# A change to a kernel

A Trainium2 kernel in raw Bass. Each change is traced through the code before it is run; then its result is given, and at the end why.

## The inputs

From the reference program:

~~~python
kernel_name = 'mk_xattn_ffn_d1_seqx_r8_d1c038'
~~~

The reference program's inputs, by name, type and shape:

~~~text
x: float32 [8, 256, 256]
ctx_2048: float32 [8, 1601, 256]
itok_BxS_0_1023: int32 [8, 256]
L0_xattn_W_kvc: float32 [256, 64]
L0_xattn_W_dq: float32 [256, 96]
L0_xattn_W_uq: float32 [96, 2048]
L0_xattn_W_qr: float32 [96, 1024]
L0_xattn_W_uk: float32 [64, 2048]
L0_xattn_W_kr: float32 [64, 64]
L0_xattn_W_uv: float32 [64, 2048]
L0_xattn_W_o: float32 [2048, 256]
L0_ffn_gate_w: float32 [256, 8]
L0_ffn_gate_b: float32 [8]
L0_ffn_expert_w: float32 [8, 256, 256]
L0_ffn_expert_b: float32 [8, 256]
~~~

## The kernel

This version passes the check below. Parts that the changes do not touch are left out, as marked.

~~~python
from contextlib import ExitStack
import numpy as np
import concourse.bass as bass
from concourse import mybir
F32 = mybir.dt.float32
F32R = mybir.dt.float32r
BF16 = mybir.dt.bfloat16
I32 = mybir.dt.int32
ALU = mybir.AluOpType
ACT = mybir.ActivationFunctionType
AX = mybir.AxisListType
P = 128
B, L, D = 8, 256, 256
LK = 1601
H, HD = 16, 128
KVC, QC, R = 64, 96, 64
LOOKBACK = 8
NE, O = 8, 256
# ... lines 19 to 21 left out
DC = D // P
TPB = L // P
TILES = B * TPB
HG = 4
GPT = H // HG
GROUPS = TILES * GPT
SLOTS = TPB * GPT
# ... lines 29 to 35 stand in the diff
NOWHERE = 8192.0
RANKS = D + 2 * NE
def kernel_program(nc, x, ctx_t, itok, w_kvc, w_dq, w_uq_t, w_qr, w_uk_t, w_kr, w_uv_t, w_o,
                   gate_w, gate_b, expert_w, expert_b, rope, w_kvc_t, out):
    with ExitStack() as ctx:
        def sb(name, shape, dt=F32):
            return ctx.enter_context(nc.sbuf_tensor(name, shape, dt))
        def sem(name):
            return ctx.enter_context(nc.semaphore(name))
        slots = nc.dram_tensor("slots", (NE * CAP, ROW), F32)
        halves = nc.dram_tensor("halves", (2 * NS * P, D), F32)
        psum = ctx.enter_context(nc.psum_tensor("psum", [P, 8 * 512], F32))
        bank = [psum[:, 512 * i:512 * i + 512] for i in range(8)]
        x_all = sb("x_all", [P, TILES, D])
# ... lines 50 to 52 left out
        we_hi, we_lo = sb("we_hi", [P, DC, NE * O], F32R), sb("we_lo", [P, DC, NE * O], F32R)
# ... lines 54 to 61 stand in the diff
        wcat = sb("wcat", [P, DC, P])
# ... lines 63 to 78 left out
        def S(name):
            if name not in block_sems:
                block_sems[name] = sem(name)
            return block_sems[name]
# ... lines 83 to 91 left out
        xT_hi = [sb(f"xT_hi{i}", [P, DC, P], F32R) for i in range(2)]
        xT_lo = [sb(f"xT_lo{i}", [P, DC, P], F32R) for i in range(2)]
# ... lines 94 to 101 stand in the diff
        ctxT = tmp("ctxT", [P, DC, B, P])
        wkvcT = tmp("wkvcT", [KVC, D])
        wuqT = tmp("wuqT", [P, H, QC])
        wukT = tmp("wukT", [P, H, KVC])
        wqr = tmp("wqr", [QC, H, R])
# ... lines 107 to 113 stand in the diff
        table_probe = tmp("table_probe", [P, 1])
# ... lines 115 to 121 stand in the diff
        veps_all = tmp("veps_all", [P, TILES])
# ... lines 123 to 129 stand in the diff
        X_PARTS = [slice(0, TPB), slice(TPB, 6), slice(6, 11), slice(11, TILES)]
        def norm_stats(dve, ts):
            for t in range(ts.start, ts.stop):
                dve.bn_stats(st_all[:, t, :], x_all[:, t, :]).then_inc(S("st_done"), 1)
# ... lines 134 to 141 left out
        def _(sp):
            def load_x(i):
                ts = X_PARTS[i]
# ... lines 145 to 186 left out
        def _(pool):
            pool.memset(half_neg[:], -0.5).then_inc(S("half_set"), 1)
            pool.memset(ident[:], 0.0).then_inc(S("ident_zero"), 1)
            pool.iota(kidx_i[:], [[1, P]], base=0, channel_multiplier=0).then_inc(S("iota_done"), 1)
            pool.wait_ge(S("ident_zero"), 1)
# ... lines 192 to 198 stand in the diff
            pool.dma_start(wg[:], gate_w.rearrange("(c p) n -> p c n", p=P)).then_inc(S("ld_eb_wg"), 16)
            pool.wait_ge(S("half_set"), 1)
            pool.wait_ge(S("veps_done"), 1)
            pool.tensor_tensor(rstd_all[:, 0:TPB], veps_all[:, 0:TPB], half_neg[:, 0:TPB], ALU.pow).then_inc(S("rstd_done"), 1)
            pool.dma_start(eb[:], expert_b.rearrange("e (a n) -> (e a) n", n=P)).then_inc(S("ld_eb_wg"), 16)
            pool.wait_ge(S("veps_done"), 2)
            ts = X_PARTS[1]
# ... lines 206 to 223 left out
        def _(dve):
# ... lines 225 to 263 left out
            dve.tensor_scalar(flag[:], bank[5][0:1, 0:1], float(P), None, ALU.is_ge).then_inc(S("flag_done"), 1)
            dve.wait_ge(S("ld_x1"), 16)
            norm_stats(dve, X_PARTS[1])
# ... lines 267 to 281 stand in the diff
                dve.wait_ge(S("wq_hi_done"), i + 1)
                dve.tensor_tensor(wq_lo[:, 8 * i:8 * i + 8, 0:KVC],
                                  bank[4 + i][0:QC, :].rearrange("p (h n) -> p h n", h=8),
                                  wq_hi[:, 8 * i:8 * i + 8, 0:KVC].bitcast(F32), ALU.subtract).then_inc(S("wq_lo_done"), 1)
# ... lines 286 to 326 left out
        def gb(name, shape, dt=F32):
            return general_mem.enter_context(nc.sbuf_tensor(name, shape, dt))
# ... lines 329 to 339 left out
        o_l = gb("o_l", [P, H * KVC])
# ... lines 341 to 346 stand in the diff
        qT = [sb(f"qT{i}", [P, HG, P]) for i in range(2)]
# ... lines 348 to 353 left out
        oT_hi = [sb(f"oT_hi{i}", [P, 2, P], F32R) for i in range(2)]
# ... lines 355 to 366 stand in the diff
        passed, weighed = sb("passed", [P, NJ, NE - 1]), sb("weighed", [P, NJ, NE - 1])
# ... lines 368 to 374 stand in the diff
        general_names = [
# ... lines 376 to 380 left out
        names = ["q_done", "qT_done", "s_done", "pT_done", "pv_done", "y_done", "xT_done", "gate_done", "e_done",
                 "nope_copied", "qT_sb", "exp_done", "pT_sb", "oT_hi_done", "xT_hi_done", "relu_done",
                 "rope_parts", "score_max", "recip_done", "oT_lo_done", "x2_done",
# ... lines 384 to 396 stand in the diff
            if not isinstance(n, int) or n > 0:
                eng.wait_ge(m[name], n)
# ... lines 399 to 462 left out
        def we_high(act, n):
            c, cols = expert_piece(n)
# ... lines 465 to 467 left out
        def we_low(pool, n):
            c, cols = expert_piece(n)
# ... lines 470 to 472 left out
        FOLDS, EXPERT_PIECES = PAIRS // 2, DC * NE // 2
# ... lines 474 to 484 stand in the diff
            return isinstance(i, int) and i >= FIRST_JOB_SLOT
        def x2_of(tile):
            return x_all[:, bass.ds(tile, 1), :].rearrange("p a d -> p (a d)")
# ... lines 488 to 495 left out
        def mm3(pe, out_ap, l_hi, l_lo, r_hi, r_lo, start=True, stop=True):
            pe.matmul(out_ap, l_hi, r_hi, start=start, stop=False)
            pe.matmul(out_ap, l_hi, r_lo, start=False, stop=False)
            return pe.matmul(out_ap, l_lo, r_hi, start=False, stop=stop)
# ... lines 500 to 508 left out
        def tiles(eng, batch_steps, tile_steps):
            with eng.Fori(0, B) as b:
                batch_steps(b)
                for j in range(TPB):
                    tile_steps(b, j, TPB * b + j)
# ... lines 514 to 520 stand in the diff
            sp.dma_start(rope_l[:], rope.rearrange("(c p) (a n) -> p c a n", p=P, a=2)).then_inc(m["g_rope_ld"], 16)
# ... lines 522 to 535 left out
        def general_pe(pe):
            for n in range(FOLDS):
                fold_o(pe, n)
            for n in range(1, B):
                x_turn(pe, n)
# ... lines 541 to 547 stand in the diff
                    for c in range(DC):
                        mm = pe.matmul(bank[n][0:KVC, 0:w], wkvc[:, c, :], ctx_l[:, c, at:at + w], start=(c == 0), stop=(c == DC - 1))
                mm.then_inc(m["g_kvT_mm"], 1)
                pe.wait_ge(m["g_kvT_sb"], 4 * (b + 1))
                for k, _ in CHUNKS:
                    at = KVC * (k % 8)
# ... lines 554 to 563 left out
            def tile(b, j, t):
# ... lines 565 to 602 left out
                for c in range(DC):
                    mm = gate_product(pe, c, 0, B_X)
# ... lines 605 to 611 stand in the diff
# ... lines 612 to 614 left out
        def general_act(act):
# ... lines 616 to 628 left out
            def tile(b, j, t):
# ... lines 630 to 646 left out
                for e in range(NE):
                    act.wait_ge(m["g_acc"], NE * t + e)
                    act.activation(eout[0][:, 0, :], bank[e // 2][:, O * (e % 2):O * (e % 2) + O], ACT.Relu,
                                   scale=gates[0][:, e:e + 1]).then_inc(m["g_relu"], 1)
            tiles(act, batch, tile)
        def general_pool(pool):
            for i in (2, 3):
# ... lines 654 to 660 stand in the diff
            pool.iota(le_l[:].bitcast(I32), [[1, LP]], base=0, channel_multiplier=0).then_inc(m["g_const"], 1)
# ... lines 662 to 665 left out
        def general_dve(dve, carry_wait, top_two):
# ... lines 667 to 671 left out
            for n in range(1, B):
# ... lines 673 to 679 stand in the diff
# ... lines 680 to 704 left out
            def tile(b, j, t):
# ... lines 706 to 767 left out
                for e in range(NE):
# ... lines 769 to 773 left out
                    dve.tensor_tensor(acc[0][:], x2_g[:] if e == 0 else acc[0][:], eout[0][:, 0, :], ALU.add
                                      ).then_inc(m["g_acc"], 1)
# ... lines 776 to 810 stand in the diff
                if g == 1 and live(t - 2, TILES):
# ... lines 812 to 851 left out
                if g == 0 and live(t - 2, TILES):
# ... lines 853 to 857 left out
# ... lines 858 to 863 stand in the diff
# ... lines 864 to 886 left out
                if live(i - 2, GROUPS):
# ... lines 888 to 895 left out
# ... lines 896 to 921 stand in the diff
        def _(act):
            def exps(i, r, half):
                for h in range(2 * half, 2 * half + 2):
# ... lines 925 to 941 stand in the diff
                if isinstance(i, int) and i == 0:
# ... lines 943 to 951 left out
                if live(i - 2, GROUPS):
                    at_least(act, "pT_done", i - 1)
                    at_least(act, "pv_done", i - 3)
                    act.copy(pT[r][:], B_PT[:, :].rearrange("p (h n) -> p h n", h=HG)).then_inc(m["pT_sb"], 1)
                if g == 0 and live(t - 2, TILES):
# ... lines 957 to 962 stand in the diff
                    at_least(act, "qT_done", i)
                    act.copy(q_sb[1 - r][:, :, 0:KVC],
                             B_Q[:, :].rearrange("p (h n) -> p h n", h=HG)[:, :, 0:KVC]).then_inc(m["nope_copied"], 1)
# ... lines 966 to 977 left out
                if live(i - 2, GROUPS):
# ... lines 979 to 1004 stand in the diff
        def _(pool):
            def slot(b, k):
# ... lines 1007 to 1021 left out
                        pool.tensor_tensor(rstd2[:], veps2[:], half_neg[:, 0:1], ALU.pow).then_inc(m["rstd2_done"], 1)
# ... lines 1023 to 1030 left out
                    pool.tensor_tensor(rstd2[:], veps2[:], half_neg[:, 0:1], ALU.pow).then_inc(m["rstd2_done"], 1)
# ... lines 1032 to 1051 left out
                if g == 2 and live(tq, TILES):
                    at_least(pool, "mask_step", 4 * tq + 1)
                    pool.sem_inc(m["waits_passed"], 1)
                    pool.tensor_scalar(m_before[:], kidx[:], seg_t[:, 1:2], NEG, ALU.is_lt, ALU.mult).then_inc(m["mask_step"], 1)
                if g == 3 and live(tq, TILES):
# ... lines 1057 to 1085 stand in the diff
        def _(dve):
# ... lines 1087 to 1090 left out
            def top_two(step_sem, tile, steps=range(7), z=B_E):
                n = 6 * tile
                for step in steps:
# ... lines 1094 to 1106 left out
                    elif step == 3:
                        dve.tensor_tensor_scan(eq_cum[:], ones8[:], eq2[:], 0.0, ALU.mult, ALU.add).then_inc(m[step_sem], 1)
                    elif step == 4:
                        dve.scalar_tensor_tensor(out=eq_in[:], in0=eq_cum[:], scalar=need[:], in1=eq2[:],
# ... lines 1111 to 1117 stand in the diff
                dve.wait_ge(step, 1)
                dve.tensor_tensor(begun[:], counts[:, :].unsqueeze(2).to_broadcast([P, NE, NS]),
                                  block_at[:, :].unsqueeze(1).to_broadcast([P, NE, NS]), ALU.is_gt).then_inc(step, 1)
                dve.tensor_scalar(last_row[:], counts[:], float(-P), 0.0, ALU.add, ALU.max).then_inc(step, 1)
                dve.wait_ge(step, 3)
                dve.tensor_reduce(blocks[:], begun[:], AX.X, ALU.add).then_inc(step, 1)
                dve.tensor_tensor(last_row[:], last_row[:], region[:], ALU.add).then_inc(step, 1)
                dve.wait_ge(step, 5)
# ... lines 1126 to 1133 stand in the diff
                dve.tensor_reduce(job_expert[:], passed[:], AX.X, ALU.add)
                dve.tensor_tensor(weighed[:], passed[:], skip_rows[:, 0:NE - 1].unsqueeze(1).to_broadcast(shape),
# ... lines 1136 to 1141 stand in the diff
                dve.scalar_tensor_tensor(out=job_skip[:], in0=job_no[:], scalar=float(P), in1=job_skip[:], op0=ALU.mult,
                                         op1=ALU.add).then_inc(step, 1)
                dve.wait_ge(step, 13)
                dve.tensor_reduce(job_last[:], weighed[:], AX.X, ALU.add).then_inc(step, 1)
                dve.tensor_scalar(job_region[:], job_expert[:], float(CAP), None, ALU.mult)
                dve.tensor_scalar(job_cols[:], job_expert[:], float(O), None, ALU.mult)
                dve.wait_ge(step, 14)
                dve.scalar_tensor_tensor(out=job_row[:], in0=job_last[:], scalar=last_row[:, 0:1], in1=job_skip[:],
                                         op0=ALU.add, op1=ALU.min).then_inc(m["table_done"], 1)
                dve.wait_ge(m["table_done"], 1)
# ... lines 1152 to 1183 stand in the diff
                if live(i - 3, GROUPS):
# ... lines 1185 to 1208 left out
                    dve.tensor_copy(v_cur[:], kv.rearrange("p a n -> p (a n)")).then_inc(m["v_ready"], 1)
# ... lines 1210 to 1215 stand in the diff
                    at_least(dve, "s_done", i + 1)
# ... lines 1217 to 1263 left out
                        dve.tensor_scalar(gates[t % 2][:], gt2[:], 0.5, None, ALU.mult).then_inc(m["gates_ready"], 1)
                if g == 3 and live(t - 2, TILES) and gathered(t - 2):
# ... lines 1266 to 1277 left out
                    dve.tensor_tensor(filled[:], B_E[:, RANKS + NE:RANKS + 2 * NE], filled[:], ALU.add).then_inc(m["placed"], 1)
# ... lines 1279 to 1287 stand in the diff
            with dve.If(near == 1):
# ... lines 1289 to 1327 stand in the diff
_INS = ["x", "ctx_t", "itok", "w_kvc", "w_dq", "w_uq_t", "w_qr", "w_uk_t", "w_kr", "w_uv_t", "w_o",
        "gate_w", "gate_b", "expert_w", "expert_b", "rope", "w_kvc_t"]
def rope_table():
    half = R // 2
# ... lines 1332 to 1356 left out
~~~

## The check

Each version is built for the chip and then run in the instruction-level simulator with its race detector on. The run must end, and the outputs must be finite and agree with the reference within bounds. A version can fail by a data race, a semaphore race, a deadlock, NaN or inf, wrong values, a read of memory that it has not written, or a refusal by the build. The simulator fills memory that was never written with NaN and refuses most reads of bytes that still belong to an earlier tile. The race detector takes semaphore waits and drains, with what follows from them, as order. Queue order serves between TensorE's matmuls and transposes, except in the row-tile case below; on another engine it does not order a compute instruction's write after an earlier compute instruction's read, whatever the distance. It also counts as data races, when nothing orders them, two engines on one PSUM bank and 32-partition quadrant, reads included; two matmuls from different row tiles of one tiling mode into one bank and quadrant; and two Pool instructions in which different Q7 cores both read or both write the same 16 partitions, the cores being counted from each operand's start partition. A wait on an engine's compute instruction covers its earlier compute instructions. Most reads of SBUF or PSUM bytes last written under another tensor's name are refused, padding included.

## Change 1, to the kernel above

~~~diff
--- before.py
+++ after.py
@@ -29,7 +29,9 @@
 PAIRS = H // 2
 KCH = -(-LK // P)
 BIG = 3e38
-NS = 14
+NS = 13
+DENSE = GPT * (TILES - NS)
+RING = 8
 CAP = NS * P
 ROW = D + 2
 NJ = TPB * NS + NE - 1
@@ -54,8 +56,8 @@
         wg = sb("wg", [P, DC, NE])
         wg_hl = sb("wg_hl", [P, DC, 2, NE], F32R)
         gate_bias = sb("gate_bias", [P, NE])
-        bias3 = sb("bias3", [3, NE * O], BF16)
-        ones3 = sb("ones3", [3, P], BF16)
+        bias2 = sb("bias2", [2, NE * O], F32R)
+        ones2 = sb("ones2", [2, P], F32R)
         ident = sb("ident", [P, P])
         kidx = sb("kidx", [P, P])
         ropeq = sb("ropeq", [P, TPB, 2, R])
@@ -94,8 +96,8 @@
         logit, top8, need = sb("logit", [P, NE]), sb("top8", [P, NE]), sb("need", [P, 1])
         eq2, eq_cum, eq_in, gt2 = sb("eq2", [P, NE]), sb("eq_cum", [P, NE]), sb("eq_in", [P, NE]), sb("gt2", [P, NE])
         gates = [sb(f"gates{i}", [P, NE]) for i in range(2)]
-        eout = [sb(f"eout{i}", [P, 2, O]) for i in range(2)]
-        acc = [sb(f"acc{i}", [P, D]) for i in range(2)]
+        eout = [sb("eout0", [P, 2, O])]
+        acc = [sb("acc0", [P, D])]
         prep_only = ExitStack()
         def tmp(name, shape, dt=F32):
             return prep_only.enter_context(nc.sbuf_tensor(name, shape, dt))
@@ -107,7 +109,7 @@
         ropek = tmp("ropek", [P, 2, R])
         ka, kb = tmp("ka", [P, B // 2, R]), tmp("kb", [P, B // 2, R])
         eb = tmp("eb", [16, P])
-        eb_r = tmp("eb_r", [16, 2, P])
+        ones2_f = tmp("ones2_f", [2, P])
         in_lo, in_both = tmp("in_lo", [P, TILES]), tmp("in_both", [P, TILES])
         row_ok = tmp("row_ok", [P, 1])
         ones_col = tmp("ones_col", [P, 1])
@@ -115,7 +117,7 @@
         kidx_i = tmp("kidx_i", [P, P], I32)
         token_i, region_i = tmp("token_i", [P, TILES], I32), tmp("region_i", [P, NE], I32)
         job_no_i, block_at_i = tmp("job_no_i", [P, NJ], I32), tmp("block_at_i", [P, NS], I32)
-        tmp("ring_room", [P, 26 * P])
+        tmp("ring_room", [P, 20 * P])
         wdq = tmp("wdq", [P, DC, QC])
         st_all = tmp("st_all", [P, TILES, 6])
         mv_all = tmp("mv_all", [P, TILES, 2])
@@ -123,7 +125,7 @@
         rstd_all = tmp("rstd_all", [P, TILES])
         xn = [tmp(f"xn{i}", [P, TPB, D]) for i in range(2)]
         xnT = tmp("xnT", [P, DC, TPB * P])
-        eb3 = tmp("eb3", [16, 3, P], BF16)
+        eb2 = tmp("eb2", [16, 2, P], F32R)
         wuvT = tmp("wuvT", [P, H, KVC])
         wo_raw = tmp("wo_raw", [P, H, D])
         we_raw = tmp("we_raw", [P, DC, NE * O])
@@ -192,7 +194,7 @@
             pool.affine_select(out=ident[:], in_=ident[:], compare_op=ALU.not_equal, fill=1.0, base=0,
                                pattern=[[-1, P]], channel_multiplier=1).then_inc(S("ident_done"), 1)
             pool.memset(ones_col[:], 1.0).then_inc(S("ones_set"), 1)
-            pool.memset(ones3[:], 1.0).then_inc(S("ones_set"), 1)
+            pool.memset(ones2_f[:], 1.0).then_inc(S("ones_set"), 1)
             pool.memset(ones8[:], 1.0).then_inc(S("ones_set"), 1)
             pool.dma_start(ropek[:], rope[0:P, :].rearrange("p (a n) -> p a n", a=2)).then_inc(S("ld_rope"), 16)
             pool.dma_start(seg_i[:], itok).then_inc(S("ld_seg"), 16)
@@ -267,15 +269,13 @@
             add_eps(dve, X_PARTS[1])
             dve.wait_ge(S("ld_eb_wg"), 32)
             dve.tensor_copy(wg_hl[:, :, 0, :], wg[:]).then_inc(S("wg_done"), 1)
-            dve.tensor_copy(eb3[:, 0, :], eb[:]).then_inc(S("eb_step"), 1)
+            dve.tensor_copy(eb2[:, 0, :], eb[:]).then_inc(S("eb_step"), 1)
             dve.wait_ge(S("wg_done"), 1)
             dve.tensor_tensor(wg_hl[:, :, 1, :], wg[:], wg_hl[:, :, 0, :].bitcast(F32), ALU.subtract).then_inc(S("wg_done"), 1)
-            for r in range(2):
-                dve.wait_ge(S("eb_step"), 2 * r + 1)
-                src = eb[:] if r == 0 else eb_r[:, 0, :]
-                dve.tensor_tensor(eb_r[:, r, :], src, eb3[:, r, :], ALU.subtract).then_inc(S("eb_step"), 1)
-                dve.wait_ge(S("eb_step"), 2 * r + 2)
-                dve.tensor_copy(eb3[:, r + 1, :], eb_r[:, r, :]).then_inc(S("eb_step"), 1)
+            dve.wait_ge(S("eb_step"), 1)
+            dve.tensor_tensor(eb2[:, 1, :], eb[:], eb2[:, 0, :].bitcast(F32), ALU.subtract).then_inc(S("eb_step"), 1)
+            dve.wait_ge(S("ones_set"), 3)
+            dve.tensor_copy(ones2[:], ones2_f[:]).then_inc(S("eb_step"), 1)
             dve.wait_ge(S("wqr_hi_done"), 1)
             dve.tensor_tensor(wq_lo[:, :, KVC:P], wqr[:], wq_hi[:, :, KVC:P].bitcast(F32), ALU.subtract).then_inc(S("wq_lo_done"), 1)
             for i in range(2):
@@ -341,6 +341,9 @@
         x2_g = gb("x2_g", [P, D])
         oT_hi_l, oT_lo_l = gb("oT_hi_l", [P, PAIRS, P], F32R), gb("oT_lo_l", [P, PAIRS, P], F32R)
         general_mem.close()
+        late_mem = ExitStack()
+        half = [late_mem.enter_context(nc.sbuf_tensor(f"half{i}", [P, NS, D], F32)) for i in range(2)]
+        late_mem.close()
         q_sb = [sb(f"q_sb{i}", [P, HG, P]) for i in range(2)]
         rope_a = [sb(f"rope_a{i}", [P, HG, R]) for i in range(2)]
         rope_b = [sb(f"rope_b{i}", [P, HG, R]) for i in range(2)]
@@ -355,12 +358,14 @@
         oT_lo = [sb(f"oT_lo{i}", [P, 2, P], F32R) for i in range(2)]
         m_after, m_before = sb("m_after", [P, P]), sb("m_before", [P, P])
         mask = [sb(f"mask{i}", [P, P]) for i in range(2)]
-        wanted = [sb(f"wanted{i}", [P, ROW]) for i in range(4)]
-        jx_hi = [sb(f"jx_hi{i}", [P, DC, P], F32R) for i in range(2)]
-        jx_lo = [sb(f"jx_lo{i}", [P, DC, P], F32R) for i in range(2)]
-        jout = [sb(f"jout{i}", [P, D]) for i in range(4)]
-        jidx = [sb(f"jidx{i}", [P, 1], I32) for i in range(4)]
-        is_high = [sb(f"is_high{i}", [P, 1]) for i in range(4)]
+        acc += [sb(f"acc{i}", [P, D]) for i in (1, 2)]
+        eout += [sb(f"eout{i}", [P, 2, O]) for i in (1, 2, 3)]
+        wanted = [sb(f"wanted{i}", [P, ROW]) for i in range(RING)]
+        jx_hi = [sb(f"jx_hi{i}", [P, DC, P], F32R) for i in range(4)]
+        jx_lo = [sb(f"jx_lo{i}", [P, DC, P], F32R) for i in range(4)]
+        jout = [sb(f"jout{i}", [P, D]) for i in range(RING)]
+        jidx = [sb(f"jidx{i}", [P, 1], I32) for i in range(RING)]
+        is_high = [sb(f"is_high{i}", [P, 1]) for i in range(RING)]
         counts, blocks, blocks_to = sb("counts", [P, NE]), sb("blocks", [P, NE]), sb("blocks_to", [P, NE])
         begun = sb("begun", [P, NE, NS])
         skip_rows, last_row, row_step = sb("skip_rows", [P, NE]), sb("last_row", [P, NE]), sb("row_step", [P, NE])
@@ -368,7 +373,6 @@
         job_expert, job_skip, job_last = sb("job_expert", [P, NJ]), sb("job_skip", [P, NJ]), sb("job_last", [P, NJ])
         job_region, job_seen, job_drop = sb("job_region", [P, NJ]), sb("job_seen", [P, NJ]), sb("job_drop", [P, NJ])
         job_row, job_cols = sb("job_row", [P, NJ], I32), sb("job_cols", [P, NJ], I32)
-        half = [sb(f"half{i}", [P, NS, D]) for i in range(2)]
         B_Q, B_E, B_QT, B_PT, _, _, B_Y, B_X = bank
         B_S = [bank[4 + i].rearrange("p (h n) -> p h n", h=HG) for i in range(2)]
         B_O = B_X
@@ -384,13 +388,13 @@
                  "ln_step", "x2n_done", "xT_lo_done", "gates_ready", "gate_step", "logit_part", "qc_split", "mask_step",
                  "v_ready", "x_normed", "x_turned", "x_columns", "latent_mm", "latent_sb", "wo_hi_done",
                  "wo_lo_done", "fold_o_mm", "we_hi_done", "we_lo_done", "qc_hi_done", "waits_passed",
-                 "rope_joined", "prob_normed", "rstd2_done", "acc_step", "out_stored0", "out_stored1",
+                 "rope_joined", "prob_normed", "rstd2_done", "acc_step", "dense_stored",
                  "chosen", "rank_done", "place_step", "placed", "token_set", "sent0", "sent1", "table_step", "table_done",
-                 "ld_job0", "ld_job1", "ld_job2", "ld_job3", "jT_done", "jx_hi_done", "jx_lo_done", "jidx_done", "is_high_done",
-                 "je_done", "jrelu_done", "put0", "put1", "put2", "put3", "half_added", "sum_stored",
+                 *(f"ld_job{i}" for i in range(RING)), *(f"put{i}" for i in range(RING)), "jT_done", "jx_hi_done", "jx_lo_done", "jidx_done", "is_high_done",
+                 "je_done", "jrelu_done", "half_added", "sum_stored",
                  *(f"ld_half{i}" for i in range(8))]
         m = {n: sem(n) for n in names}
-        shared = ("latent", "fold", "wo_", "we_", "x_", "waits", "logit", "out_stored", "sent", "ld_", "put", "sum_stored")
+        shared = ("latent", "fold", "wo_", "we_", "x_", "waits", "logit", "dense_stored", "sent", "ld_", "put", "sum_stored")
         near_only = [n for n in names if not n.startswith(shared)]
         m.update({n: m[near] for n, near in zip(general_names, near_only)})
         def at_least(eng, name, n):
@@ -474,11 +478,19 @@
         def piece_of(i, count):
             return isinstance(i, int) and 0 <= i < count
         main = ctx.enter_context(nc.Block())
-        EXPERT_BANKS = [bank[4], bank[5]]
-        FIRST_JOB_SLOT = GROUPS + 2
-        IN_SLOTS = 4
-        JOB_TURNED = [B_QT, B_PT]
-        SUM_PARTS = [slice(4 * n, min(4 * n + 4, NS)) for n in range(4)]
+        Z = [bank[4], bank[5]]
+        FIRST_JOB_SLOT = GROUPS + 1
+        IN_SLOTS = 5
+        EARLY_DENSE = GPT
+        JOB_TURNED = [B_QT, B_Q, B_PT, B_X]
+        SUM_PARTS = [slice(0, 4), slice(4, 8), slice(8, 11), slice(11, NS)]
+        def job_bank(j):
+            return 1 if j < EARLY_DENSE - 1 else (j - EARLY_DENSE + 1) % 2
+        def dense_bank(f):
+            return 0 if f < EARLY_DENSE else (job_bank(NJ - 1) + 1 + f - EARLY_DENSE) % 2
+        def bank_free(eng, n_job, n_dense):
+            at_least(eng, "jrelu_done", n_job)
+            at_least(eng, "relu_done", n_dense)
         def gathered(tile):
             return not isinstance(tile, int) or tile < NS
         def job_slot(i):
@@ -514,7 +526,7 @@
         def no_steps(*_):
             pass
         def general_sp(sp):
-            sp.wait_ge(S("ld_bias3"), 48)
+            sp.wait_ge(S("ld_bias"), 32)
             sp.wait_ge(m["latent_mm"], B - 1)
             sp.wait_ge(m["fold_o_mm"], FOLDS)
             sp.wait_ge(m["we_lo_done"], EXPERT_PIECES)
@@ -541,7 +553,7 @@
                 latent(pe, n)
             pe.wait_ge(m["latent_sb"], B - 1)
             pe.wait_ge(m["we_lo_done"], EXPERT_PIECES)
-            pe.wait_ge(S("ld_bias3"), 48)
+            pe.wait_ge(S("ld_bias"), 32)
             def batch(b):
                 pe.wait_ge(m["g_ctx_ld"], 32 * (b + 1))
                 for n, (at, w) in enumerate(PIECES):
@@ -605,7 +617,7 @@
                 mm.then_inc(m["g_gate_mm"], 1)
                 for kc in range(GPT):
                     cols = slice(512 * kc, 512 * kc + 512)
-                    pe.matmul(bank[kc][:, :], ones3[:], bias3[:, cols], start=True, stop=False)
+                    pe.matmul(bank[kc][:, :], ones2[:], bias2[:, cols], start=True, stop=False)
                     for c in range(DC):
                         mm = mm3(pe, bank[kc][:, :], xT_hi[0][:, c, :], xT_lo[0][:, c, :], we_hi[:, c, cols], we_lo[:, c, cols],
                                  start=False, stop=(c == DC - 1))
@@ -654,7 +666,7 @@
                 late_rstd(pool, i)
             for n in range(EXPERT_PIECES):
                 we_low(pool, n)
-            pool.wait_ge(S("ld_bias3"), 48)
+            pool.wait_ge(S("ld_bias"), 32)
             pool.wait_ge(m["latent_mm"], B - 1)
             pool.wait_ge(m["fold_o_mm"], FOLDS)
             pool.wait_ge(m["we_lo_done"], EXPERT_PIECES)
@@ -673,7 +685,7 @@
                 if n < B - 1:
                     x_norm(dve, n + 1)
                 latent_copy(dve, n)
-            dve.wait_ge(S("ld_bias3"), 48)
+            dve.wait_ge(S("ld_bias"), 32)
             dve.wait_ge(m["latent_mm"], B - 1)
             dve.wait_ge(m["latent_sb"], B - 1)
             dve.wait_ge(m["fold_o_mm"], FOLDS)
@@ -776,35 +788,67 @@
             tiles(dve, batch, tile)
         @main.tensor
         def _(pe):
-            def job_turn(j):
-                pe.wait_ge(m[f"ld_job{j % 4}"], 16 * (j // 4 + 1))
+            def turn(j):
+                pe.wait_ge(m[f"ld_job{j % RING}"], 16 * (j // RING + 1))
                 if j == 0:
                     pe.wait_ge(m["qT_sb"], GROUPS)
                 if j == 1:
+                    pe.wait_ge(m["nope_copied"], GROUPS)
+                    pe.wait_ge(m["rope_parts"], GROUPS)
+                if j == 2:
                     pe.wait_ge(m["pT_sb"], GROUPS)
-                at_least(pe, "jx_lo_done", j - 1)
+                if j == 3:
+                    pe.wait_ge(m["oT_lo_done"], GROUPS)
+                at_least(pe, "jx_lo_done", j - 3)
                 for c in range(DC):
-                    mm = pe.transpose(JOB_TURNED[j % 2][:, P * c:P * c + P], wanted[j % 4][:, P * c:P * c + P], ident[:])
+                    mm = pe.transpose(JOB_TURNED[j % 4][:, P * c:P * c + P], wanted[j % RING][:, P * c:P * c + P], ident[:])
                 mm.then_inc(m["jT_done"], 1)
+            def product(j):
+                at = pe.value_load(job_cols[0:1, j:j + 1], min_val=0, max_val=O * (NE - 1))
+                pe.wait_ge(m["jx_lo_done"], j + 1)
+                if j == 0:
+                    pe.wait_ge(m["score_max"], 2 * GROUPS)
+                if j < EARLY_DENSE:
+                    bank_free(pe, j if j < EARLY_DENSE - 1 else 0, EARLY_DENSE if j == EARLY_DENSE - 1 else 0)
+                else:
+                    bank_free(pe, j - 1, 0)
+                cols = bass.ds(at, O)
+                z = Z[job_bank(j)][:, 0:O]
+                pe.matmul(z, ones2[:], bias2[:, cols], start=True, stop=False)
+                for c in range(DC):
+                    mm = mm3(pe, z, jx_hi[j % 4][:, c, :], jx_lo[j % 4][:, c, :], we_hi[:, c, cols], we_lo[:, c, cols],
+                             start=False, stop=(c == DC - 1))
+                mm.then_inc(m["je_done"], 1)
             def job(j):
                 if j == 0:
                     pe.wait_ge(m["table_done"], 1)
-                    pe.wait_ge(S("ld_bias3"), 48)
+                    turn(0)
+                    turn(1)
+                    product(0)
+                    turn(2)
+                else:
+                    if j + 2 < NJ:
+                        turn(j + 2)
+                    product(j)
+            def dense(f):
+                kc, j = f % GPT, (NS + f // GPT) % 2
+                if f == 0:
+                    pe.wait_ge(S("ld_bias"), 32)
                     pe.wait_ge(m["we_lo_done"], EXPERT_PIECES)
-                    pe.wait_ge(m["score_max"], 2 * GROUPS)
-                    job_turn(0)
-                at = pe.value_load(job_cols[0:1, j:j + 1], min_val=0, max_val=O * (NE - 1))
-                if j + 1 < NJ:
-                    job_turn(j + 1)
-                pe.wait_ge(m["jx_lo_done"], j + 1)
-                at_least(pe, "jrelu_done", j - 1)
-                cols = bass.ds(at, O)
-                z = EXPERT_BANKS[j % 2][:, 0:O]
-                pe.matmul(z, ones3[:], bias3[:, cols], start=True, stop=False)
+                    pe.wait_ge(m["score_max"], 2 * GROUPS - 2)
+                elif f < EARLY_DENSE:
+                    bank_free(pe, 0, f)
+                elif f < EARLY_DENSE + 2:
+                    bank_free(pe, NJ - 1 + f - EARLY_DENSE, 0)
+                else:
+                    bank_free(pe, 0, f - 1)
+                cols = slice(512 * kc, 512 * kc + 512)
+                z = Z[dense_bank(f)]
+                pe.matmul(z, ones2[:], bias2[:, cols], start=True, stop=False)
                 for c in range(DC):
-                    mm = mm3(pe, z, jx_hi[j % 2][:, c, :], jx_lo[j % 2][:, c, :], we_hi[:, c, cols], we_lo[:, c, cols],
+                    mm = mm3(pe, z, xT_hi[j][:, c, :], xT_lo[j][:, c, :], we_hi[:, c, cols], we_lo[:, c, cols],
                              start=False, stop=(c == DC - 1))
-                mm.then_inc(m["je_done"], 1)
+                mm.then_inc(m["e_done"], 1)
             def slot(b, k):
                 i, g, t = SLOTS * b + k, k % GPT, TPB * b + k // GPT
                 r = k % 2
@@ -858,6 +902,8 @@
                     for c in range(DC):
                         mm = pe.transpose(B_E[:, P * c:P * c + P], row[j][:, P * c:P * c + P], ident[:])
                     mm.then_inc(m["xT_done"], 1)
+                if isinstance(i, int) and GROUPS <= i < GROUPS + EARLY_DENSE:
+                    dense(i - GROUPS)
                 if g == 2 and live(t - 2, TILES) and gathered(t - 2):
                     at_least(pe, "chosen", t - 1)
                     pe.matmul(B_E[:, RANKS:RANKS + NE], before16[:], chosen16[:], start=True, stop=True)
@@ -896,26 +942,13 @@
                     mm.then_inc(m["pv_done"], 1)
                 if job_slot(i):
                     job(i - FIRST_JOB_SLOT)
-            def dense(fd):
-                kc, j = fd % GPT, (fd // GPT) % 2
-                if fd < 2:
-                    pe.wait_ge(m["jrelu_done"], NJ - 1 + fd)
-                else:
-                    pe.wait_ge(m["relu_done"], fd - 1)
-                cols = slice(512 * kc, 512 * kc + 512)
-                z = EXPERT_BANKS[(NJ + fd) % 2]
-                pe.matmul(z, ones3[:], bias3[:, cols], start=True, stop=False)
-                for c in range(DC):
-                    mm = mm3(pe, z, xT_hi[j][:, c, :], xT_lo[j][:, c, :], we_hi[:, c, cols], we_lo[:, c, cols],
-                             start=False, stop=(c == DC - 1))
-                mm.then_inc(m["e_done"], 1)
             near = pe.value_load(flag[0:1, 0:1], min_val=0, max_val=1)
             with pe.If(near == 1):
                 walk(pe, slot)
                 for j in range(IN_SLOTS, NJ):
                     job(j)
-                for fd in range(GPT * (TILES - NS)):
-                    dense(fd)
+                for f in range(EARLY_DENSE, DENSE):
+                    dense(f)
             with pe.Else():
                 general_pe(pe)
         @main.scalar
@@ -925,17 +958,32 @@
                     e = act.activation(prob[r][:, h, :], nsc[r][:, h, :], ACT.Exp, bias=nmax[r][:, h:h + 1], scale=-1.0,
                                        accum_out=psum_h[r][:, h:h + 1])
                 return e
-            def job_relu(j):
+            def job_high(j):
+                act.wait_ge(m["jT_done"], j + 1)
+                at_least(act, "je_done", j - 3)
+                act.copy(jx_hi[j % 4][:], JOB_TURNED[j % 4][:, 0:D].rearrange("p (c n) -> p c n", c=DC)
+                         ).then_inc(m["jx_hi_done"], 1)
+            def job(j):
+                if j == 0:
+                    job_high(0)
+                    job_high(1)
+                if 0 < j and j + 2 < NJ:
+                    job_high(j + 2)
                 act.wait_ge(m["je_done"], j + 1)
-                at_least(act, f"put{j % 4}", 16 * (j // 4))
-                act.activation(jout[j % 4][:], EXPERT_BANKS[j % 2][:, 0:O], ACT.Relu, scale=0.5).then_inc(m["jrelu_done"], 1)
-            def job(j):
-                act.wait_ge(m["jT_done"], j + 1)
-                at_least(act, "je_done", j - 1)
-                act.copy(jx_hi[j % 2][:], JOB_TURNED[j % 2][:, 0:D].rearrange("p (c n) -> p c n", c=DC)
-                         ).then_inc(m["jx_hi_done"], 1)
-                if j > 0:
-                    job_relu(j - 1)
+                at_least(act, f"put{j % RING}", 16 * (j // RING))
+                act.activation(jout[j % RING][:], Z[job_bank(j)][:, 0:O], ACT.Relu, scale=0.5).then_inc(m["jrelu_done"], 1)
+                if j == 0:
+                    job_high(2)
+            def dense(f):
+                kc, tile = f % GPT, NS + f // GPT
+                act.wait_ge(m["e_done"], f + 1)
+                if kc == 0:
+                    act.wait_ge(m["gates_ready"], tile - NS + 1)
+                at_least(act, "acc_step", 2 * (f - 3))
+                for e in range(2):
+                    a = act.activation(eout[f % 4][:, e, :], Z[dense_bank(f)][:, O * e:O * e + O], ACT.Relu,
+                                       scale=gates[tile % 2][:, 2 * kc + e:2 * kc + e + 1])
+                a.then_inc(m["relu_done"], 1)
             def slot(b, k):
                 i, g, t = SLOTS * b + k, k % GPT, TPB * b + k // GPT
                 r = k % 2
@@ -957,6 +1005,8 @@
                     j = (k // GPT) % 2
                     at_least(act, "xT_done", t - 1)
                     at_least(act, "gate_done", t - 3)
+                    if isinstance(t, int) and t - 2 == NS + 2:
+                        act.wait_ge(m["e_done"], GPT)
                     act.copy(xT_hi[j][:], B_E[:, 0:D].rearrange("p (c n) -> p c n", c=DC)).then_inc(m["xT_hi_done"], 1)
                 if live(i + 1, GROUPS):
                     at_least(act, "rope_parts", i + 2)
@@ -979,26 +1029,17 @@
                     at_least(act, "pv_done", i - 1)
                     at_least(act, "y_done", i - 3)
                     act.copy(oT_hi[r][:], B_O[:, 0:D].rearrange("p (q n) -> p q n", q=2)).then_inc(m["oT_hi_done"], 1)
+                if isinstance(i, int) and GROUPS <= i < GROUPS + EARLY_DENSE:
+                    dense(i - GROUPS)
                 if job_slot(i):
                     job(i - FIRST_JOB_SLOT)
-            def dense(fd):
-                kc, tile, r = fd % GPT, NS + fd // GPT, fd % 2
-                act.wait_ge(m["e_done"], fd + 1)
-                if kc == 0:
-                    act.wait_ge(m["gates_ready"], tile - NS + 1)
-                at_least(act, "acc_step", 2 * (fd - 1))
-                for e in range(2):
-                    a = act.activation(eout[r][:, e, :], EXPERT_BANKS[(NJ + fd) % 2][:, O * e:O * e + O], ACT.Relu,
-                                       scale=gates[tile % 2][:, 2 * kc + e:2 * kc + e + 1])
-                a.then_inc(m["relu_done"], 1)
             near = act.value_load(flag[0:1, 0:1], min_val=0, max_val=1)
             with act.If(near == 1):
                 walk(act, slot)
                 for j in range(IN_SLOTS, NJ):
                     job(j)
-                job_relu(NJ - 1)
-                for fd in range(GPT * (TILES - NS)):
-                    dense(fd)
+                for f in range(EARLY_DENSE, DENSE):
+                    dense(f)
             with act.Else():
                 general_act(act)
         @main.gpsimd
@@ -1057,29 +1098,18 @@
                     at_least(pool, "mask_step", 4 * tq + 3)
                     at_least(pool, "score_max", 2 * (i - 3))
                     pool.tensor_tensor(mask[(k // GPT + 1) % 2][:], m_before[:], m_after[:], ALU.add).then_inc(m["mask_step"], 1)
-                if job_slot(i):
-                    job(i - FIRST_JOB_SLOT)
+                if job_slot(i - 1):
+                    job(i - 1 - FIRST_JOB_SLOT)
             def job(j):
                 pool.wait_ge(m["jidx_done"], j + 1)
                 pool.wait_ge(m["jrelu_done"], j + 1)
-                pool.indirect_dma_start(halves.ap(), bass.IndirectOffsetOnAxis(jidx[j % 4][:, 0:1], 0), jout[j % 4][:], None,
-                                        bounds_check=2 * NS * P - 1, oob_is_err=False).then_inc(m[f"put{j % 4}"], 16)
-            def dense(fd):
-                kc, j, tile, r = fd % GPT, (fd // GPT) % 2, NS + fd // GPT, fd % 2
-                pool.wait_ge(m["relu_done"], fd + 1)
-                if kc > 0:
-                    pool.wait_ge(m["acc_step"], 2 * fd)
-                pool.tensor_tensor(acc[j][:], x_all[:, tile, :] if kc == 0 else acc[j][:], eout[r][:, 0, :],
-                                   ALU.add).then_inc(m["acc_step"], 1)
-                pool.wait_ge(m["acc_step"], 2 * fd + 1)
-                pool.tensor_tensor(acc[j][:], acc[j][:], eout[r][:, 1, :], ALU.add).then_inc(m["acc_step"], 1)
+                pool.indirect_dma_start(halves.ap(), bass.IndirectOffsetOnAxis(jidx[j % RING][:, 0:1], 0), jout[j % RING][:], None,
+                                        bounds_check=2 * NS * P - 1, oob_is_err=False).then_inc(m[f"put{j % RING}"], 16)
             near = pool.value_load(flag[0:1, 0:1], min_val=0, max_val=1)
             with pool.If(near == 1):
                 walk(pool, slot)
-                for j in range(IN_SLOTS, NJ):
+                for j in range(IN_SLOTS - 1, NJ):
                     job(j)
-                for fd in range(GPT * (TILES - NS)):
-                    dense(fd)
             with pool.Else():
                 general_pool(pool)
         @main.vector
@@ -1111,7 +1141,7 @@
                                                  op0=ALU.is_le, op1=ALU.mult).then_inc(m[step_sem], 1)
                     elif step == 5:
                         dve.tensor_tensor(gt2[:], gt2[:], eq_in[:], ALU.add).then_inc(m[step_sem], 1)
-            def job_table():
+            def count_blocks():
                 step = m["table_step"]
                 dve.wait_ge(m["placed"], NS)
                 dve.tensor_tensor(counts[:], filled[:], region[:], ALU.subtract).then_inc(step, 1)
@@ -1126,8 +1156,10 @@
                 dve.tensor_tensor_scan(blocks_to[:], ones8[:], blocks[:], 0.0, ALU.mult, ALU.add).then_inc(step, 1)
                 dve.tensor_scalar(skip_rows[:], blocks[:], float(-P), float(CAP), ALU.mult, ALU.add).then_inc(step, 1)
                 dve.tensor_tensor(row_step[:, 0:NE - 1], last_row[:, 1:NE], last_row[:, 0:NE - 1], ALU.subtract).then_inc(step, 1)
+            shape = [P, NJ, NE - 1]
+            def experts_of_jobs():
+                step = m["table_step"]
                 dve.wait_ge(step, 8)
-                shape = [P, NJ, NE - 1]
                 dve.tensor_tensor(passed[:], job_no[:, :].unsqueeze(2).to_broadcast(shape),
                                   blocks_to[:, 0:NE - 1].unsqueeze(1).to_broadcast(shape), ALU.is_ge).then_inc(step, 1)
                 dve.wait_ge(step, 9)
@@ -1136,6 +1168,8 @@
                                   ALU.mult).then_inc(step, 1)
                 dve.wait_ge(step, 10)
                 dve.tensor_reduce(job_skip[:], weighed[:], AX.X, ALU.add).then_inc(step, 1)
+            def rows_of_jobs():
+                step = m["table_step"]
                 dve.wait_ge(step, 11)
                 dve.tensor_tensor(weighed[:], passed[:], row_step[:, 0:NE - 1].unsqueeze(1).to_broadcast(shape),
                                   ALU.mult).then_inc(step, 1)
@@ -1152,32 +1186,43 @@
                 dve.tensor_tensor(job_seen[:], job_skip[:], job_row[:], ALU.subtract).then_inc(step, 1)
                 dve.wait_ge(step, 15)
                 dve.tensor_scalar(job_drop[:], job_seen[:], token[:, 0:1], NOWHERE, ALU.is_gt, ALU.mult).then_inc(step, 1)
+            def prepare(j):
+                if j == 0:
+                    dve.wait_ge(m["table_step"], 16)
+                dve.wait_ge(m[f"ld_job{j % RING}"], 16 * (j // RING + 1))
+                at_least(dve, f"put{j % RING}", 16 * (j // RING))
+                dve.tensor_scalar(is_high[j % RING][:], wanted[j % RING][:, D + 1:ROW], job_region[:, j:j + 1], float(NS * P),
+                                  ALU.is_lt, ALU.mult).then_inc(m["is_high_done"], 1)
+                dve.wait_ge(m["jx_hi_done"], j + 1)
+                at_least(dve, "je_done", j - 3)
+                dve.tensor_tensor(jx_lo[j % 4][:], JOB_TURNED[j % 4][:, 0:D].rearrange("p (c n) -> p c n", c=DC),
+                                  jx_hi[j % 4][:].bitcast(F32), ALU.subtract).then_inc(m["jx_lo_done"], 1)
+                dve.wait_ge(m["is_high_done"], j + 1)
+                dve.scalar_tensor_tensor(out=jidx[j % RING][:], in0=is_high[j % RING][:], scalar=job_drop[:, j:j + 1],
+                                         in1=wanted[j % RING][:, D:D + 1], op0=ALU.add, op1=ALU.add).then_inc(m["jidx_done"], 1)
             def job(j):
                 if j == 0:
-                    dve.wait_ge(m["table_step"], 16)
-                dve.wait_ge(m[f"ld_job{j % 4}"], 16 * (j // 4 + 1))
-                at_least(dve, f"put{j % 4}", 16 * (j // 4))
-                dve.tensor_scalar(is_high[j % 4][:], wanted[j % 4][:, D + 1:ROW], job_region[:, j:j + 1], float(NS * P), ALU.is_lt,
-                                  ALU.mult).then_inc(m["is_high_done"], 1)
-                dve.wait_ge(m["jx_hi_done"], j + 1)
-                at_least(dve, "je_done", j - 1)
-                dve.tensor_tensor(jx_lo[j % 2][:], JOB_TURNED[j % 2][:, 0:D].rearrange("p (c n) -> p c n", c=DC),
-                                  jx_hi[j % 2][:].bitcast(F32), ALU.subtract).then_inc(m["jx_lo_done"], 1)
-                dve.wait_ge(m["is_high_done"], j + 1)
-                dve.scalar_tensor_tensor(out=jidx[j % 4][:], in0=is_high[j % 4][:], scalar=job_drop[:, j:j + 1],
-                                         in1=wanted[j % 4][:, D:D + 1], op0=ALU.add, op1=ALU.add).then_inc(m["jidx_done"], 1)
-            def add_halves():
-                for n, ts in enumerate(SUM_PARTS):
-                    for h in range(2):
-                        dve.wait_ge(m[f"ld_half{2 * n + h}"], 16)
-                        at_least(dve, "half_added", 2 * n + h)
-                        dve.tensor_tensor(x_all[:, ts, :], x_all[:, ts, :], half[h][:, ts, :], ALU.add).then_inc(m["half_added"], 1)
+                    prepare(0)
+                    prepare(1)
+                if j + 2 < NJ:
+                    prepare(j + 2)
+            def dense(f):
+                kc, n = f % GPT, f // GPT
+                dve.wait_ge(m["relu_done"], f + 1)
+                for e in range(2):
+                    at_least(dve, "acc_step", 2 * f + e)
+                    dve.tensor_tensor(acc[n][:], x2_of(NS + n) if kc == 0 and e == 0 else acc[n][:], eout[f % 4][:, e, :],
+                                      ALU.add).then_inc(m["acc_step"], 1)
+            def add_halves(n):
+                ts = SUM_PARTS[n]
+                for h in range(2):
+                    dve.wait_ge(m[f"ld_half{2 * n + h}"], 16)
+                    at_least(dve, "half_added", 2 * n + h)
+                    dve.tensor_tensor(x_all[:, ts, :], x_all[:, ts, :], half[h][:, ts, :], ALU.add).then_inc(m["half_added"], 1)
             def slot(b, k):
                 i, g, t = SLOTS * b + k, k % GPT, TPB * b + k // GPT
                 r = k % 2
                 bv = b + (k - 2) // SLOTS
-                if isinstance(i, int) and i == GROUPS:
-                    job_table()
                 if g == 1 and live(t - 2, TILES):
                     at_least(dve, "gate_done", t - 1)
                     top_two("gate_step", t - 2, [0])
@@ -1210,6 +1255,8 @@
                 if g == 0 and live(t - 2, TILES):
                     j = (k // GPT) % 2
                     at_least(dve, "xT_hi_done", t - 1)
+                    if isinstance(t, int) and t - 2 == NS + 2:
+                        dve.wait_ge(m["e_done"], GPT)
                     dve.tensor_tensor(xT_lo[j][:], B_E[:, 0:D].rearrange("p (c n) -> p c n", c=DC), xT_hi[j][:].bitcast(F32),
                                       ALU.subtract).then_inc(m["xT_lo_done"], 1)
                 if live(i, GROUPS):
@@ -1279,9 +1326,17 @@
                 if g == 3 and live(t - 1, TILES):
                     j = (k // GPT - 1) % 2
                     at_least(dve, "rstd2_done", t)
-                    at_least(dve, f"sent{j}", 32 * (b + (k // GPT - 1) // 2))
+                    if isinstance(t, int) and t - 1 >= NS:
+                        dve.wait_ge(m[f"sent{j}"], 32 * len(range(j, NS, 2)))
+                        dve.wait_ge(m["xT_done"], t - 2)
+                    else:
+                        at_least(dve, f"sent{j}", 32 * (b + (k // GPT - 1) // 2))
                     dve.tensor_scalar(row[j][:, 0:D], x2_of(t - 1), mv2[:, 0:1], rstd2[:], ALU.subtract, ALU.mult
                                       ).then_inc(m["x2n_done"], 1)
+                if isinstance(i, int) and GPT * NS + 8 <= i < GPT * NS + 11:
+                    (count_blocks, experts_of_jobs, rows_of_jobs)[i - GPT * NS - 8]()
+                if isinstance(i, int) and GROUPS < i <= GROUPS + EARLY_DENSE:
+                    dense(i - GROUPS - 1)
                 if job_slot(i):
                     job(i - FIRST_JOB_SLOT)
             near = dve.value_load(flag[0:1, 0:1], min_val=0, max_val=1)
@@ -1289,39 +1344,48 @@
                 walk(dve, slot)
                 for j in range(IN_SLOTS, NJ):
                     job(j)
-                add_halves()
+                for f in range(EARLY_DENSE, DENSE):
+                    dense(f)
+                    if f % 2 == 0 and f > EARLY_DENSE:
+                        add_halves((f - EARLY_DENSE) // 2 - 1)
+                add_halves(3)
             with dve.Else():
                 general_dve(dve, carry_wait, top_two)
         @main.sync
         def _(sp):
-            for r in range(3):
-                sp.dma_start(bias3[r:r + 1, :], eb3[:, r, :]).then_inc(S("ld_bias3"), 16)
+            for r in range(2):
+                sp.dma_start(bias2[r:r + 1, :].bitcast(F32), eb2[:, r, :].bitcast(F32)).then_inc(S("ld_bias"), 16)
             near = sp.value_load(flag[0:1, 0:1], min_val=0, max_val=1)
             with sp.If(near == 1):
                 sp.wait_ge(S("padded"), 16 * NE)
+                sp.wait_ge(S("ld_bias"), 32)
                 for j in range(TPB):
-                    sp.wait_ge(m[f"sent{j}"], 32 * (NS // TPB))
+                    sp.wait_ge(m[f"sent{j}"], 32 * len(range(j, NS, TPB)))
                 sp.wait_ge(m["table_done"], 1)
                 for j in range(NJ):
                     at = sp.value_load(job_row[0:1, j:j + 1], min_val=0, max_val=NE * CAP - P)
-                    at_least(sp, "jT_done", j - 3)
-                    at_least(sp, "jidx_done", j - 3)
-                    sp.dma_start(wanted[j % 4][:], slots.ap()[bass.ds(at, P), :]).then_inc(m[f"ld_job{j % 4}"], 16)
-                for j in range(4):
-                    sp.wait_ge(m[f"put{j}"], 16 * len(range(j, NJ, 4)))
+                    at_least(sp, "jT_done", j - RING + 1)
+                    at_least(sp, "jidx_done", j - RING + 1)
+                    sp.dma_start(wanted[j % RING][:], slots.ap()[bass.ds(at, P), :]).then_inc(m[f"ld_job{j % RING}"], 16)
+                    if j == 16:
+                        sp.wait_ge(m["acc_step"], 2 * GPT)
+                        sp.dma_start(out[NS], acc[0][:]).then_inc(m["dense_stored"], 16)
+                for j in range(RING):
+                    sp.wait_ge(m[f"put{j}"], 16 * len(range(j, NJ, RING)))
                 for n, ts in enumerate(SUM_PARTS):
                     for h in range(2):
                         rows = slice(P * (NS * h + ts.start), P * (NS * h + ts.stop))
                         sp.dma_start(half[h][:, ts, :], halves.ap()[rows, :].rearrange("(t p) d -> p t d", p=P)
                                      ).then_inc(m[f"ld_half{2 * n + h}"], 16)
                 for n, ts in enumerate(SUM_PARTS):
+                    if n == 2:
+                        sp.wait_ge(m["acc_step"], 4 * GPT)
+                        sp.dma_start(out[NS + 1], acc[1][:]).then_inc(m["dense_stored"], 16)
                     sp.wait_ge(m["half_added"], 2 * n + 2)
                     sp.dma_start(out[ts].rearrange("t p d -> p t d"), x_all[:, ts, :]).then_inc(m["sum_stored"], 16)
-                for n in range(TPB):
-                    sp.wait_ge(m["acc_step"], 2 * GPT * (n + 1))
-                    sp.dma_start(out[NS + n], acc[n][:]).then_inc(m[f"out_stored{n}"], 16)
-                for n in range(TPB):
-                    sp.wait_ge(m[f"out_stored{n}"], 16)
+                sp.wait_ge(m["acc_step"], 6 * GPT)
+                sp.dma_start(out[NS + 2], acc[2][:]).then_inc(m["dense_stored"], 16)
+                sp.wait_ge(m["dense_stored"], 48)
                 sp.wait_ge(m["sum_stored"], 16 * len(SUM_PARTS))
             with sp.Else():
                 general_sp(sp)
~~~

### Trace

1. Hunks in order.
- Constants: NS 14→13, DENSE=12, RING=8. So NJ=33 and CAP=1664.
- bias3/ones3 (bf16) become bias2/ones2 (F32R). eb3/eb_r become eb2/ones2_f.
- acc and eout grow to 3 and 4 buffers, allocated in the main area. ring_room shrinks.
- `half` is allocated under `late_mem`, which closes at once, so later tensors share its bytes.
- Rings: wanted, jout, jidx, is_high 4→8; jx 2→4.
- Semaphores: dense_stored, ld_job0-7, put0-7, ld_bias.
- PE/ACT/DVE: four dense pieces move to slots 64-67 (their adds on DVE to slots 65-68), jobs start at slot 65, and the turns use banks 2, 0, 3, 7.
- Pool: loses dense; its jobs run one slot later.
- DVE: the table is split over slots 60-62, dense adds appear, add_halves is split. SP: stores and waits follow.

2. Bias operands. `eb2[:, 0, :]` is written by VectorE, then `dve.wait_ge(S("eb_step"), 1)`, then the residual. `ones2` is copied after `ones_set` 3, and the printed Pool memsets give three increments ahead of any Pool wait on VectorE's veps. The two DMAs bitcast both sides to F32, so there is no cast; the Trainium skill's DMA page says casts need GpSimd. Each raises ld_bias by 16 and the waiters ask for 32. Both operands have K=2 at partition 0 and share F32R, which is legal as far as the printed lines show. A builder rule on F32R that arrives through a DMA is not shown.

3. Does eb2, read in the main block, lie under something written early? It sits past ring_room with xn and xnT, roughly 45 KB into the area. By the visible sizes, with three score-sized pairs added for lines left out, that is around `wanted`. SP now waits `S("ld_bias")` 32 before its first wanted load; jx writes follow ld_job through jT_done. Closed for those.

4. ring_room falls by 3072 bytes and eb_r→ones2_f by 512, so xn moves down by about 3.5 KB, to near 38 KB. Early main tensors up to mask total 18432 bytes visible plus lines 348-353, which are left out. Three score-sized pairs there would make about 30.7 KB, below 38 KB. acc1/2 and eout1-3, 8192 bytes, follow and are first written at slot 65 or later. The deciding lines are left out; nothing printed shows an overlap.

5. Does `half` (2×13312=26624 bytes) reach acc1 or acc2, still live at the end? Visible tensors before acc1 total 18432, and 8192 more are needed from the left-out lines. nsc, prob and pT, [P,4,128] pairs indexed by `r`, are used but not printed; if there, they give 12288. Then half stays under q_sb..mask. SP loads half after every put; a put follows jrelu_done and jidx_done, hence earlier ACT, DVE and (through je_done) PE work. Each part is loaded before its add, under its own name.

6. Banks for dense and jobs. dense(0..3) use bank 4, jobs 0..2 bank 5. dense(0) waits score_max 126, which is group 62, the last even group. job 0 waits 128. dense(1) waits relu_done 1, and so on. Job 3 goes to bank 4, `(3-4+1)%2=0`, with relu_done 4. Job 4 in bank 5 waits jrelu_done 3, covering job 2; job 5 waits 4, covering job 3. Job 32 is in bank 5. dense(4): bank 4, jrelu_done 32, covering job 31. dense(5): bank 5, 33. dense(6): relu_done 5. Each reuse is ordered.

7. Turns. Turn 1 uses B_Q after nope_copied and rope_parts 64; turn 2 B_PT after pT_sb 64; turn 3 B_X after oT_lo_done 64. Turn j≥4 waits jx_lo_done j-3, which is job j-4. jx_hi[j%4] waits je_done j-3. All match four buffers.

8. Is there a cycle at slot 65? PE: turn 0, turn 1, product 0 (needs jx_lo_done 1), turn 2. ACT: high 0, high 1, relu 0, high 2. DVE: dense(0), prepare 0, 1, 2. prepare 2 needs high 2, which needs product 0, which needs prepare 0. No cycle. Slot 66: turn 3 needs oT_lo from DVE slot 66, reached after prepare 2, which needs only slot-65 work. Pool's job 0 at slot 66 needs jrelu_done 1 and jidx_done 1. Slots 66..69 give jobs 0..3, and the loop starts at IN_SLOTS-1=4. Nothing is skipped.

9. Are slots 59-62 integers? The walk is left out, but `live(i + 1, GROUPS)` at i=63 has to be decided at build, or ACT would wait rope_parts 65. So batch 7 is unrolled in a form with known i. Tile 12 is placed at i=59 and count_blocks runs at i=60 waiting placed 13. Steps reach 8, 11 and 16 through the same waits as before.

10. Tile buffers. Tile 13 uses xT[1]; tile 15 overwrites it at i=68. ACT and DVE wait e_done 4, so dense(3) has read it. gates[1] is rewritten by DVE for tile 15 after dense(3) in DVE order, which waited relu_done 4. Row: tile 13 waits sent1 192 (6×32), tile 14 sent0 224, tile 15 sent1 192 plus xT_done 14. SP waits the same totals.

11. Dense sums. eout[f%4] waits acc_step 2(f-3), exactly piece f-4's two adds. The DVE adds wait 2f+e. acc indices are 0..2. SP stores at 8, 16 and 24. dense_stored is awaited only at 48, so shared increments cannot satisfy a partial wait.

12. Rings of eight. wanted reload waits jT_done and jidx_done j-7, covering job j-8; jout and jidx wait put 16*(j//8). At j=16 SP waits acc_step 8, produced by slot 68 independently of loads 17 onward. DVE's add_halves between dense pieces depends on puts, already free of dense. NOWHERE 8192 exceeds 3328.

13. Forecast. The riskiest new access is the half load over reused bytes, closed for walk tensors by the put waits; its reach and the F32R bias DMA rest on unprinted lines. No printed line leads to a failure, so a pass is expected.

Verdict before the run: it passes the check (chance of passing: 74 in 100).

### Result

The version passed the check. It also gave the right result on a Trainium2 chip.

## Why change 1 passed

A near version failed with a data race:

~~~text
RaceCondition: Single-core race (core 0)
WRITE(wanted6) without proper synchronization with prior op READ(eb2) that updates ld_bias to 16, but this WRITE only waited on ld_bias >= 0. Both are SDMA packets (numbered per (queue, engine) ring, over the whole run, in the order their producers registered them): prior is packets on HWDGE queue of SP (qSPDynamicHW) engines 0,1,2,3,4,5,6,7,8,9,10,11,12,13,14,15 (#21 on engine 0); current is packets on HWDGE queue of SP (qSPDynamicHW) engines 0,1,2,3,4,5,6,7,8,9,10,11,12,13,14,15 (#29 on engine 0): the two DMAs spray these bytes over their engines differently (or the simulator does not know w [cut]
[cut]
~~~

From that version to this one:

~~~diff
--- before.py
+++ after.py
@@ -1359,4 +1359,5 @@
             with sp.If(near == 1):
                 sp.wait_ge(S("padded"), 16 * NE)
+                sp.wait_ge(S("ld_bias"), 32)
                 for j in range(TPB):
                     sp.wait_ge(m[f"sent{j}"], 32 * len(range(j, NS, TPB)))
~~~

The easiest place to break is the reuse of early bytes by the larger ring. `eb2` is a `tmp` tensor; SP reads it in the two bias DMAs at the head of its main block, and the ring `wanted` later takes those bytes. SP loads j = 0 to 7 get nothing from `at_least(sp, "jT_done", j - RING + 1)`, which first asks for 1 at j = 8. `table_done` comes from VectorE's table and says nothing of the bias DMAs, and PE's wait in `dense` at f = 0 does not hold SP back.

The line that keeps it right is `sp.wait_ge(S("ld_bias"), 32)`, which stands before the loop of loads. Both DMAs raise `ld_bias` by 16, so 32 means both have read `eb2`.

The near version lacks only that line. Its message names the pair: WRITE(wanted6) against READ(eb2), with a wait on `ld_bias` of only 0, both on SP's queue. The message gives the ground, that the two DMAs spray these bytes over their engines differently (or that the simulator cannot tell; it is cut there). This agrees with the Trainium skill's DMA page: nothing orders DMAs across the 16 engines, and a wait on the completion semaphore does order them. The earlier kernel had no such SP wait on its `near` path; its four-deep ring and other layout likely kept these bytes apart, which the printed lines do not settle.

The trace in hindsight. The forecast was right. Step 3 decided it: it asked what lies over `eb2`, named `wanted`, and closed it with "SP now waits `S("ld_bias")` 32 before its first wanted load". The near run confirms both the overlap and the line.

Steps 4 and 5 rest on left-out lines: three score-sized pairs were inferred, and with them `wanted6` starts at about 18432 + 12288 + 8192 + 6 × 1032 = 45104 bytes, near the 45 KB given for `eb2`. Step 9's unrolled walk, step 8's place of the `oT_lo` write and step 10's place of the gate write were also inferred. Step 13 ranked the `half` load as riskiest, though the near run broke at the `wanted` load. The pass settles the doubts on `half` and the F32R bias DMA for this build.

To carry over. When a ring deepens over bytes that an earlier DMA reads, check that the issuing engine waits on that DMA's full semaphore count, or on an increment that follows another engine's wait for it, before the ring's first loads, since waits derived from ring reuse do not cover them and the shared queue need not order the two DMAs.
